# Two-layer cross-attention with expert feed-forward over 32 batches in fp32

A Trainium2 kernel in Tile, and a series of changes to it. Each change is traced through the code, then its result is given.

The first phase runs 32 batches through a software pipeline: in iteration `b` batch `b + 1` is projected and its score maxima are taken, batch `b` is exponentiated and multiplied with its values, and batch `b - 1` is projected out, normalised and gated. TensorE writes matmuls and transposes into the pools `ps_sc`, `ps_mx` and `ps_pp`, which take eight PSUM banks together, and VectorE and ScalarE evacuate them into SBUF. After `p1.close()` the second phase counts the first layer's top-2 choices into `cw`, then handles groups of four batches. The generator `front` does the first layer's experts, the masked attention and the second gate of group `g + 1`, step by step between the experts of group `g`. Pools hand out slots by tag, and accesses of one tile are ordered by the dependencies recorded as the code is traced.

## The inputs

The reference program's inputs, by name, type and shape:

~~~text
x: float32 [32, 112, 256]
ctx_1024: float32 [32, 375, 256]
mask_Bx1xS2_fk0: float32 [32, 1, 375]
L0_xattn_w_q: float32 [256, 256]
L0_xattn_w_kv: float32 [512, 256]
L0_xattn_w_out: float32 [256, 256]
L0_xattn_b_out: float32 [256]
L0_ffn_gate_w: float32 [8, 256]
L0_ffn_gate_b: float32 [8]
L0_ffn_expert_w: float32 [8, 256, 256]
L0_ffn_expert_b: float32 [8, 256]
L1_ffn_W1: float32 [8, 512, 256]
L1_ffn_b1: float32 [8, 512]
L1_ffn_W2: float32 [8, 256, 512]
L1_ffn_b2: float32 [8, 256]
L1_ffn_Wg: float32 [8, 256]
L1_ffn_bg: float32 [8]
~~~

## The kernel

This version passes the check below.

~~~python
from contextlib import ExitStack
import concourse.bass as bass
import concourse.tile as tile
from concourse import mybir
from concourse.masks import make_identity
from concourse._compat import with_exitstack
F32 = mybir.dt.float32
AF = mybir.ActivationFunctionType
ALU = mybir.AluOpType
AX = mybir.AxisListType
PSUM = bass.MemoryType.PSUM
B, S, D = 32, 112, 256
S2 = 375
NC3, CK = 3, 125
H, HD = 16, 16
E = 8
HID = 512
G = 4
NG = B // G
T = G * S
EPS = 1e-5
NEG = -1.0e9
BIG = 3.0e38
@with_exitstack
def tile_xattn_ffn_d2(
    ctx: ExitStack,
    tc: tile.TileContext,
    x: bass.AP,
    cx: bass.AP,
    cxT: bass.AP,
    mask: bass.AP,
    wqT: bass.AP,
    wkT: bass.AP,
    wvT: bass.AP,
    woT: bass.AP,
    bo: bass.AP,
    gw0: bass.AP,
    gb0: bass.AP,
    weT: bass.AP,
    beT: bass.AP,
    w1T: bass.AP,
    b1T: bass.AP,
    w2T: bass.AP,
    b2: bass.AP,
    gw1: bass.AP,
    gb1: bass.AP,
    out: bass.AP,
):
    nc = tc.nc
    P = 128
    const = ctx.enter_context(tc.tile_pool(name="const", bufs=1))
    keep = ctx.enter_context(tc.tile_pool(name="keep", bufs=1))
    small = ctx.enter_context(tc.tile_pool(name="small", bufs=4))
    ident = const.tile([P, P], F32, name="ident")
    make_identity(nc, ident)
    mhalf = const.tile([P, 1], F32, name="mhalf")
    nc.gpsimd.memset(mhalf, -0.5)
    e16 = const.tile([P, 1], F32, name="e16")
    nc.vector.tensor_reduce(
        e16, ident.rearrange("p (j r) -> p j r", r=32)[:, :, 16], AX.X, ALU.add
    )
    fall = const.tile([S, E], F32, name="fall")
    for e in range(E):
        nc.gpsimd.memset(fall[:, e : e + 1], float(E - e))
    we_sb = const.tile([P, E, 2, D], F32, name="we_sb")
    be_sb = const.tile([P, E, 2], F32, name="be_sb")
    b1_sb = const.tile([P, E, 4], F32, name="b1_sb")
    b2_sb = const.tile([E, D], F32, name="b2_sb")
    gw1_sb = const.tile([P, 2, E], F32, name="gw1_sb")
    gb1_sb = const.tile([S, E], F32, name="gb1_sb")
    def load_later_weights():
        nc.gpsimd.dma_start(we_sb, weT)
        nc.gpsimd.dma_start(be_sb, beT)
        nc.gpsimd.dma_start(b1_sb, b1T)
        nc.gpsimd.dma_start(b2_sb, b2)
        nc.gpsimd.dma_start(gw1_sb, gw1)
        nc.gpsimd.dma_start(gb1_sb, gb1.broadcast_to([S, E]))
    xs = [keep.tile([S, D], F32, name=f"xs_{b}") for b in range(B)]
    xnTg = [keep.tile([P, 2, G, S], F32, name=f"xnT_{g}") for g in range(NG)]
    gl0 = keep.tile([S, B, E], F32, name="gl0")
    def layernorm(dst, src):
        st = small.tile([S, 6], F32, name="ln_st")
        nc.vector.bn_stats(st, src)
        mv = small.tile([S, 2], F32, name="ln_mv")
        nc.vector.bn_aggr(mv, st)
        ve = small.tile([S, 1], F32, name="ln_ve")
        nc.vector.tensor_scalar(ve, mv[:, 1:2], EPS, None, ALU.add)
        rs = small.tile([S, 1], F32, name="ln_rs")
        nc.gpsimd.tensor_tensor(rs, ve, mhalf[:S], ALU.pow)
        nc.vector.tensor_scalar(dst, src, mv[:, 0:1], rs, ALU.subtract, ALU.mult)
    def top2(pool, gl, n):
        def wide(t):
            return t.unsqueeze(2).to_broadcast([S, n, E])
        fb = fall.unsqueeze(1).to_broadcast([S, n, E])
        cur, hots, tops = gl, [], []
        for r in range(2):
            m = pool.tile([S, n], F32, name=f"t2_m{r}")
            nc.vector.tensor_reduce(m, cur, AX.X, ALU.max)
            eq = pool.tile([S, n, E], F32, name=f"t2_eq{r}")
            nc.vector.tensor_tensor(eq, cur, wide(m), ALU.is_equal)
            nc.vector.tensor_tensor(eq, eq, fb, ALU.mult)
            mf = pool.tile([S, n], F32, name=f"t2_mf{r}")
            nc.vector.tensor_reduce(mf, eq, AX.X, ALU.max)
            oh = pool.tile([S, n, E], F32, name=f"t2_oh{r}")
            nc.vector.tensor_tensor(oh, eq, wide(mf), ALU.is_equal)
            hots.append(oh)
            tops.append(m)
            if r == 0:
                nxt = pool.tile([S, n, E], F32, name="t2_nxt")
                nc.vector.scalar_tensor_tensor(nxt, oh, -BIG, cur, ALU.mult, ALU.add)
                cur = nxt
        return hots, tops
    p1 = ExitStack()
    w1p = p1.enter_context(tc.tile_pool(name="w1p", bufs=1))
    ld = p1.enter_context(tc.tile_pool(name="ld", bufs=3))
    wk = p1.enter_context(tc.tile_pool(name="wk", bufs=2))
    xnp = p1.enter_context(tc.tile_pool(name="xnp", bufs=3))
    ptp = p1.enter_context(tc.tile_pool(name="ptp", bufs=10))
    ps_sc = p1.enter_context(tc.tile_pool(name="ps_sc", bufs=2, space=PSUM))
    ps_mx = p1.enter_context(tc.tile_pool(name="ps_mx", bufs=2, space=PSUM))
    ps_pp = p1.enter_context(tc.tile_pool(name="ps_pp", bufs=2, space=PSUM))
    wqp = w1p.tile([P, 2, H, 32], F32, name="wqp")
    wkp = w1p.tile([P, 2, H, 32], F32, name="wkp")
    wv_sb = w1p.tile([P, 2, D], F32, name="wv_sb")
    wo_sb = w1p.tile([P, 2, D], F32, name="wo_sb")
    bo_sb = w1p.tile([S, D], F32, name="bo_sb")
    gw0_sb = w1p.tile([P, 2, E], F32, name="gw0_sb")
    gb0_sb = w1p.tile([S, E], F32, name="gb0_sb")
    with tc.tile_pool(name="stage", bufs=2) as stage:
        for wp, src in ((wkp, wkT), (wqp, wqT)):
            ws = stage.tile([P, 2, D], F32, name="ws")
            nc.sync.dma_start(ws, src)
            nc.gpsimd.memset(wp, 0.0)
            for k in range(2):
                nc.vector.tensor_copy(
                    wp[:, k, :, 0:HD], ws[:, k, :].rearrange("p (h d) -> p h d", d=HD)
                )
    nc.gpsimd.dma_start(wv_sb, wvT)
    nc.gpsimd.dma_start(wo_sb, woT)
    nc.gpsimd.dma_start(bo_sb, bo.broadcast_to([S, D]))
    nc.gpsimd.dma_start(gw0_sb, gw0)
    nc.gpsimd.dma_start(gb0_sb, gb0.broadcast_to([S, E]))
    nms = [wk.tile([S, 4, 4, 32], F32, name=f"nm_{i}", bufs=1) for i in range(2)]
    for nm in nms:
        nc.gpsimd.memset(nm, 0.0)
    st1 = [dict() for _ in range(B)]
    def a_load(b):
        s = st1[b]
        s["cT"] = ld.tile([P, 2, S2], F32, name="cT")
        nc.sync.dma_start(s["cT"], cxT[b])
        s["x"] = ld.tile([S, D], F32, name="xt")
        nc.sync.dma_start(s["x"], x[b])
    def a_norm(b):
        s = st1[b]
        s["xn"] = xnp.tile([S, D], F32, name="xn")
        layernorm(s["xn"], s["x"])
        s["xb"] = wk.tile([S, D], F32, name="xb", bufs=4)
        nc.gpsimd.tensor_tensor(s["xb"], s["x"], bo_sb, ALU.add)
    def a_xT(b):
        s = st1[b]
        pt = ps_pp.tile([P, 512], F32, name="pp")
        for k in range(2):
            nc.tensor.transpose(
                pt[:, k * S : (k + 1) * S], s["xn"][:, k * P : (k + 1) * P], ident[:S, :S]
            )
        s["xnT"] = wk.tile([P, 2, S], F32, name="xnT")
        nc.vector.tensor_copy(s["xnT"].rearrange("p k t -> p (k t)"), pt[:, : 2 * S])
    def a_proj(b):
        s = st1[b]
        cT = s["cT"]
        s["kT"] = kT = wk.tile([P, 4, S2], F32, name="kT")
        for g in range(4):
            pk = ps_pp.tile([P, 512], F32, name="pp")
            for k in range(2):
                nc.tensor.matmul(
                    pk[:, :S2],
                    wkp[:, k, 4 * g : 4 * g + 4, :].rearrange("p h r -> p (h r)"),
                    cT[:, k, :],
                    start=(k == 0),
                    stop=(k == 1),
                )
            if g % 2 == 0:
                nc.scalar.activation(kT[:, g, :], pk[:, :S2], AF.Identity, bias=e16)
            else:
                nc.vector.tensor_scalar(kT[:, g, :], pk[:, :S2], e16, None, ALU.add)
        pq = ps_pp.tile([P, 512], F32, name="pp")
        for g in range(4):
            for k in range(2):
                nc.tensor.matmul(
                    pq[:, g * S : (g + 1) * S],
                    wqp[:, k, 4 * g : 4 * g + 4, :].rearrange("p h r -> p (h r)"),
                    s["xnT"][:, k, :],
                    start=(k == 0),
                    stop=(k == 1),
                )
        s["qT"] = qT = wk.tile([P, 4, S], F32, name="qT")
        nc.scalar.activation(
            qT.rearrange("p g t -> p (g t)"), pq[:, : 4 * S], AF.Copy, scale=HD**-0.5
        )
        s["va"] = va = wk.tile([CK, NC3, H, HD + 1], F32, name="va")
        nc.gpsimd.memset(va[:, :, :, HD : HD + 1], 1.0)
        for c in range(NC3):
            pv = ps_pp.tile([P, 512], F32, name="pp")
            for k in range(2):
                nc.tensor.matmul(
                    pv[:CK, :D],
                    cT[:, k, c * CK : (c + 1) * CK],
                    wv_sb[:, k, :],
                    start=(k == 0),
                    stop=(k == 1),
                )
            src = pv[:CK, :D].rearrange("p (h d) -> p h d", d=HD)
            if c == 1:
                nc.vector.tensor_copy(va[:, c, :, 0:HD], src)
            else:
                nc.scalar.copy(va[:, c, :, 0:HD], src)
    def a_max(b, h):
        s = st1[b]
        g, j = h // 4, h % 4
        r = slice(32 * j, 32 * j + 32)
        pm = ps_mx.tile([S, 512], F32, name="pm")
        nc.tensor.matmul(
            pm[:, :S2], s["qT"][r, g, :], s["kT"][r, g, :], start=True, stop=True
        )
        nc.vector.tensor_reduce(
            nms[b % 2][:, g, j, 16:17], pm[:, :S2], AX.X, ALU.max, negate=True
        )
    def a_qaug(b):
        s = st1[b]
        pn = ps_pp.tile([P, 512], F32, name="pp")
        for g in range(4):
            nc.tensor.matmul(
                pn[:, g * S : (g + 1) * S],
                nms[b % 2][:, g, :, :].rearrange("p j r -> p (j r)"),
                ident[:S, :S],
                start=True,
                stop=True,
            )
        s["qa"] = wk.tile([P, 4, S], F32, name="qa")
        nc.vector.tensor_tensor(
            s["qa"].rearrange("p g t -> p (g t)"),
            pn[:, : 4 * S],
            s["qT"].rearrange("p g t -> p (g t)"),
            ALU.add,
        )
    def a_exp(b, u):
        s = st1[b]
        c, jp = u // 2, u % 2
        psc = ps_sc.tile([CK, 2, 512], F32, name="psc")
        for g in range(4):
            for jj in range(2):
                j = 2 * jp + jj
                r = slice(32 * j, 32 * j + 32)
                nc.tensor.matmul(
                    psc[:, jj, g * S : (g + 1) * S],
                    s["kT"][r, g, c * CK : (c + 1) * CK],
                    s["qa"][r, g, :],
                    start=True,
                    stop=True,
                )
        pT = ptp.tile([CK, 2, 4 * S], F32, name="pT")
        nc.scalar.activation(pT, psc[:, :, : 4 * S], AF.Exp)
        s.setdefault("pT", {})[(c, jp)] = pT
    def a_pv(b):
        s = st1[b]
        po = ps_pp.tile([P, 512], F32, name="pp")
        w = HD + 1
        for h in range(H):
            g, j = h // 4, h % 4
            for c in range(NC3):
                nc.tensor.matmul(
                    po[:S, h * w : (h + 1) * w],
                    s["pT"][(c, j // 2)][:, j % 2, g * S : (g + 1) * S],
                    s["va"][:, c, h, :],
                    start=(c == 0),
                    stop=(c == NC3 - 1),
                )
        pov = po[:S, : H * w].rearrange("p (h d) -> p h d", d=w)
        ri = small.tile([S, H], F32, name="ri")
        nc.vector.reciprocal(ri, pov[:, :, HD])
        s["at"] = wk.tile([S, H, HD], F32, name="at")
        nc.vector.tensor_tensor(
            s["at"], pov[:, :, 0:HD], ri.unsqueeze(2).to_broadcast([S, H, HD]), ALU.mult
        )
    def a_atT(b):
        s = st1[b]
        pt = ps_pp.tile([P, 512], F32, name="pp")
        at = s["at"].rearrange("p h d -> p (h d)")
        for k in range(2):
            nc.tensor.transpose(
                pt[:, k * S : (k + 1) * S], at[:, k * P : (k + 1) * P], ident[:S, :S]
            )
        s["atT"] = wk.tile([P, 2, S], F32, name="atT")
        nc.scalar.copy(s["atT"].rearrange("p k t -> p (k t)"), pt[:, : 2 * S])
    def a_out(b):
        s = st1[b]
        po = ps_pp.tile([P, 512], F32, name="pp")
        for k in range(2):
            nc.tensor.matmul(
                po[:S, :D], s["atT"][:, k, :], wo_sb[:, k, :], start=(k == 0), stop=(k == 1)
            )
        nc.vector.tensor_tensor(xs[b], po[:S, :D], s["xb"], ALU.add)
        s["xn1"] = xnp.tile([S, D], F32, name="xn1")
        layernorm(s["xn1"], xs[b])
    def a_gate(b):
        s = st1[b]
        g, i = b // G, b % G
        pt = ps_pp.tile([P, 512], F32, name="pp")
        for k in range(2):
            nc.tensor.transpose(
                pt[:, k * S : (k + 1) * S], s["xn1"][:, k * P : (k + 1) * P], ident[:S, :S]
            )
        nc.scalar.copy(
            xnTg[g][:, :, i, :], pt[:, : 2 * S].rearrange("p (k t) -> p k t", t=S)
        )
    def a_logit(b):
        g, i = b // G, b % G
        pg = ps_pp.tile([P, 512], F32, name="pp")
        for k in range(2):
            nc.tensor.matmul(
                pg[:S, :E], xnTg[g][:, k, i, :], gw0_sb[:, k, :], start=(k == 0), stop=(k == 1)
            )
        nc.vector.tensor_tensor(gl0[:, b, :], pg[:S, :E], gb0_sb, ALU.add)
        st1[b].clear()
    for b in range(-1, B + 1):
        nxt, prv = b + 1, b - 1
        if b == -1:
            for q in range(2):
                a_load(q)
            a_norm(0)
        if b + 2 < B and b >= 0:
            a_load(b + 2)
        if b + 2 < B:
            a_norm(b + 2) if b >= 0 else a_norm(1)
        if b == 1:
            load_later_weights()
        if nxt < B:
            a_xT(nxt)
        if 0 <= prv:
            a_atT(prv)
        if nxt < B:
            a_proj(nxt)
        if 0 <= prv:
            a_out(prv)
        for u in range(6):
            if nxt < B:
                for h in range((16 * u + 5) // 6, (16 * (u + 1) + 5) // 6):
                    a_max(nxt, h)
            if 0 <= b < B:
                a_exp(b, u)
        if 0 <= prv:
            a_gate(prv)
        if 0 <= b < B:
            a_pv(b)
        if 0 <= prv:
            a_logit(prv)
        if nxt < B:
            a_qaug(nxt)
    p1.close()
    wts = ctx.enter_context(tc.tile_pool(name="wts", bufs=1))
    l2 = ctx.enter_context(tc.tile_pool(name="l2", bufs=2))
    ps_mm = ctx.enter_context(tc.tile_pool(name="ps_mm", bufs=3, space=PSUM))
    ps_y = ctx.enter_context(tc.tile_pool(name="ps_y", bufs=2, space=PSUM))
    ps_ms = ctx.enter_context(tc.tile_pool(name="ps_ms", bufs=3, space=PSUM))
    w1_sb, w2_sb = [], []
    st2 = [dict() for _ in range(B)]
    def load_keys(b):
        if b < B:
            st2[b]["cT"] = l2.tile([P, 2, S2], F32, name="cT2")
            nc.sync.dma_start(st2[b]["cT"], cxT[b])
            st2[b]["mk"] = l2.tile([S, S2], F32, name="mk")
            nc.sync.dma_start(st2[b]["mk"], mask[b].broadcast_to([S, S2]))
    def load_values(b):
        if b < B:
            st2[b]["c"] = l2.tile([CK, NC3, D], F32, name="cN")
            nc.sync.dma_start(st2[b]["c"], cx[b].rearrange("(c p) d -> p c d", p=CK))
    for b in range(2):
        load_keys(b)
    for b in range(2):
        load_values(b)
    for e in range(E):
        w1e = wts.tile([P, 2, HID], F32, name=f"w1_{e}")
        nc.sync.dma_start(w1e, w1T[:, e])
        w1_sb.append(w1e)
        w2e = wts.tile([P, 4, D], F32, name=f"w2_{e}")
        nc.sync.dma_start(w2e, w2T[:, e])
        w2_sb.append(w2e)
    cw = const.tile([P, E], F32, name="cw")
    cb = const.tile([P, E, 2], F32, name="cb")
    with tc.tile_pool(name="t2", bufs=1) as t2:
        ones = t2.tile([S, P], F32, name="ones")
        nc.gpsimd.memset(ones, 1.0)
        (oh1, oh2), _ = top2(t2, gl0, B)
        nc.vector.tensor_tensor(oh1, oh1, oh2, ALU.add)
        pc = ps_ms.tile([P, 512], F32, name="ms")
        nc.tensor.matmul(
            pc[:, : B * E], ones, oh1.rearrange("p b e -> p (b e)"), start=True, stop=True
        )
        nc.vector.tensor_reduce(
            cw, pc[:, : B * E].rearrange("p (b e) -> p e b", e=E), AX.X, ALU.add
        )
    nc.vector.tensor_scalar(cw, cw, 1.0 / (2 * B * S), None, ALU.mult)
    nc.vector.tensor_tensor(cb, be_sb, cw.unsqueeze(2).to_broadcast([P, E, 2]), ALU.mult)
    k2 = ctx.enter_context(tc.tile_pool(name="k2", bufs=2))
    tok = ctx.enter_context(tc.tile_pool(name="tok", bufs=4))
    grp = ctx.enter_context(tc.tile_pool(name="grp", bufs=2))
    def transposed(dst, src, scale=None):
        pt = ps_ms.tile([P, 512], F32, name="ms")
        for k in range(2):
            nc.tensor.transpose(
                pt[:, k * S : (k + 1) * S], src[:, k * P : (k + 1) * P], ident[:S, :S]
            )
        ptv = pt[:, : 2 * S].rearrange("p (k t) -> p k t", t=S)
        if scale is None:
            nc.scalar.copy(dst, ptv)
        else:
            nc.scalar.activation(dst, ptv, AF.Copy, scale=scale)
    def front(g, r):
        bs = [g * G + i for i in range(G)]
        xT = xnTg[g]
        acc = k2.tile([P, 2, T], F32, name="acc", bufs=1)
        for e in range(E):
            for hc in range(2):
                ph = ps_mm.tile([P, 512], F32, name="mm")
                for k in range(2):
                    nc.tensor.matmul(
                        ph[:, :T],
                        we_sb[:, e, k, hc * P : (hc + 1) * P],
                        xT[:, k, :, :].rearrange("p i t -> p (i t)"),
                        start=(k == 0),
                        stop=(k == 1),
                    )
                dst = acc[:, hc, :]
                if e:
                    dst = k2.tile([P, T], F32, name="rl")
                nc.scalar.activation(
                    dst, ph[:, :T], AF.Relu, bias=cb[:, e, hc : hc + 1], scale=cw[:, e : e + 1]
                )
                if e:
                    nc.vector.tensor_tensor(acc[:, hc, :], acc[:, hc, :], dst, ALU.add)
        yield
        for i, b in enumerate(bs):
            s = st2[b]
            pt = ps_ms.tile([P, 512], F32, name="ms")
            for hc in range(2):
                nc.tensor.transpose(
                    pt[:S, hc * P : (hc + 1) * P], acc[:, hc, i * S : (i + 1) * S], ident
                )
            nc.vector.tensor_tensor(xs[b], pt[:S, :D], xs[b], ALU.add)
            s["xn"] = tok.tile([S, D], F32, name="xn2")
            layernorm(s["xn"], xs[b])
        for pair in ((0, 1), (2, 3)):
            pb = [bs[i] for i in pair]
            yield
            for b in pb:
                s = st2[b]
                s["xnT"] = k2.tile([P, 2, S], F32, name="xn2T")
                transposed(s["xnT"], s["xn"], D**-0.5)
            for b in pb:
                s = st2[b]
                pl = ps_ms.tile([P, 512], F32, name="ms")
                for k in range(2):
                    nc.tensor.matmul(
                        pl[:S, :S2],
                        s["xnT"][:, k, :],
                        s["cT"][:, k, :],
                        start=(k == 0),
                        stop=(k == 1),
                    )
                s["p"] = pr = k2.tile([S, S2], F32, name="pr")
                nc.vector.scalar_tensor_tensor(pr, s["mk"], NEG, pl[:S, :S2], ALU.mult, ALU.add)
                nmx = small.tile([S, 1], F32, name="nmx")
                nc.vector.tensor_reduce(nmx, pr, AX.X, ALU.max, negate=True)
                sm = small.tile([S, 1], F32, name="sm")
                nc.scalar.activation(pr, pr, AF.Exp, bias=nmx, accum_out=sm)
                s["ri"] = small.tile([S, 1], F32, name="ri2")
                nc.vector.reciprocal(s["ri"], sm)
            for b in pb:
                load_keys(b + 2)
            yield
            for b in pb:
                s = st2[b]
                pt = ps_ms.tile([P, 512], F32, name="ms")
                for c in range(NC3):
                    nc.tensor.transpose(
                        pt[:CK, c * S : (c + 1) * S],
                        s["p"][:, c * CK : (c + 1) * CK],
                        ident[:S, :S],
                    )
                s["pT"] = k2.tile([CK, NC3, S], F32, name="pT2")
                nc.scalar.copy(s["pT"].rearrange("p c t -> p (c t)"), pt[:CK, : NC3 * S])
            for b in pb:
                s = st2[b]
                po = ps_ms.tile([P, 512], F32, name="ms")
                for c in range(NC3):
                    nc.tensor.matmul(
                        po[:S, :D],
                        s["pT"][:, c, :],
                        s["c"][:, c, :],
                        start=(c == 0),
                        stop=(c == NC3 - 1),
                    )
                nc.vector.scalar_tensor_tensor(
                    xs[b], po[:S, :D], s["ri"], xs[b], ALU.mult, ALU.add
                )
                s["xn"] = tok.tile([S, D], F32, name="xn3")
                layernorm(s["xn"], xs[b])
            for b in pb:
                load_values(b + 2)
        yield
        for i, b in enumerate(bs):
            transposed(xT[:, :, i, :], st2[b]["xn"])
            st2[b].clear()
        gl = grp.tile([S, G, E], F32, name="gl1")
        for i in range(G):
            pg = ps_ms.tile([P, 512], F32, name="ms")
            for k in range(2):
                nc.tensor.matmul(
                    pg[:S, :E], xT[:, k, i, :], gw1_sb[:, k, :], start=(k == 0), stop=(k == 1)
                )
            nc.vector.tensor_tensor(gl[:, i, :], pg[:S, :E], gb1_sb, ALU.add)
        (o1, o2), (m1, m2) = top2(grp, gl, G)
        wa = grp.tile([S, G], F32, name="wa")
        wb = grp.tile([S, G], F32, name="wb")
        nc.vector.tensor_tensor(wb, m2, m1, ALU.subtract)
        nc.scalar.activation(wb, wb, AF.Exp)
        nc.vector.tensor_scalar(wa, wb, 1.0, None, ALU.add)
        nc.vector.reciprocal(wa, wa)
        nc.vector.tensor_tensor(wb, wb, wa, ALU.mult)
        r["comb"] = comb = grp.tile([S, G, E], F32, name="comb")
        nc.vector.tensor_tensor(o1, o1, wa.unsqueeze(2).to_broadcast([S, G, E]), ALU.mult)
        nc.vector.tensor_tensor(o2, o2, wb.unsqueeze(2).to_broadcast([S, G, E]), ALU.mult)
        nc.vector.tensor_tensor(comb, o1, o2, ALU.add)
        yield
        cT = grp.tile([E, G, S], F32, name="combT")
        pt = ps_ms.tile([P, 512], F32, name="ms")
        for i in range(G):
            nc.tensor.matmul(
                pt[:E, i * S : (i + 1) * S], comb[:, i, :], ident[:S, :S], start=True, stop=True
            )
        nc.vector.tensor_copy(cT.rearrange("p i t -> p (i t)"), pt[:E, :T])
        for i, b in enumerate(bs):
            pb2 = ps_ms.tile([P, 512], F32, name="ms")
            nc.tensor.matmul(pb2[:S, :D], cT[:, i, :], b2_sb, start=True, stop=True)
            nc.vector.tensor_tensor(xs[b], pb2[:S, :D], xs[b], ALU.add)
    def experts(g, r):
        xT, comb, y = xnTg[g], r["comb"], xs[g * G : g * G + G]
        def hidden(e):
            hT = grp.tile([P, 4, T], F32, name="hT")
            for hc in range(4):
                ph = ps_mm.tile([P, 512], F32, name="mm")
                for k in range(2):
                    nc.tensor.matmul(
                        ph[:, :T],
                        w1_sb[e][:, k, hc * P : (hc + 1) * P],
                        xT[:, k, :, :].rearrange("p i t -> p (i t)"),
                        start=(k == 0),
                        stop=(k == 1),
                    )
                bias = b1_sb[:, e, hc : hc + 1]
                if hc == 3:
                    nc.vector.tensor_scalar(hT[:, hc, :], ph[:, :T], bias, 0.0, ALU.add, ALU.max)
                else:
                    nc.scalar.activation(hT[:, hc, :], ph[:, :T], AF.Relu, bias=bias)
            return hT
        hT = hidden(0)
        for e in range(E):
            hN = hidden(e + 1) if e + 1 < E else None
            for i in range(G):
                py = ps_y.tile([S, 512], F32, name="py")
                for hc in range(4):
                    nc.tensor.matmul(
                        py[:, :D],
                        hT[:, hc, i * S : (i + 1) * S],
                        w2_sb[e][:, hc, :],
                        start=(hc == 0),
                        stop=(hc == 3),
                    )
                nc.vector.scalar_tensor_tensor(
                    y[i], py[:, :D], comb[:, i, e : e + 1], y[i], ALU.mult, ALU.add
                )
            hT = hN
            yield
        for i in range(G):
            nc.gpsimd.dma_start(out[g * G + i], y[i])
    cur = {}
    for _ in front(0, cur):
        pass
    for g in range(NG):
        new = {}
        work = front(g + 1, new) if g + 1 < NG else iter(())
        for _ in experts(g, cur):
            next(work, None)
        for _ in work:
            pass
        cur = new
def kernel(**inputs):
    import numpy as _np
    import concourse.bacc as _bacc
    import concourse.tile as _tile
    from concourse import mybir as _mybir
    from concourse.bass_utils import run_bass_kernel_spmd as _run
    a = {k: _np.asarray(v) for k, v in inputs.items()}
    def rows(w):
        n, k = w.shape
        return w.T.reshape(k // 128, 128, n).transpose(1, 0, 2)
    def expert_rows(w):
        e, n, k = w.shape
        return w.transpose(0, 2, 1).reshape(e, k // 128, 128, n).transpose(2, 0, 1, 3)
    def expert_cols(v):
        e, n = v.shape
        return v.reshape(e, n // 128, 128).transpose(2, 0, 1)
    c = a["ctx_1024"]
    wkv = a["L0_xattn_w_kv"]
    laid = {
        "x": a["x"],
        "cx": c,
        "cxT": c.transpose(0, 2, 1).reshape(B, 2, 128, S2).transpose(0, 2, 1, 3),
        "mask": a["mask_Bx1xS2_fk0"],
        "wqT": rows(a["L0_xattn_w_q"]),
        "wkT": rows(wkv[:D]),
        "wvT": rows(wkv[D:]),
        "woT": rows(a["L0_xattn_w_out"]),
        "bo": a["L0_xattn_b_out"].reshape(1, D),
        "gw0": rows(a["L0_ffn_gate_w"]),
        "gb0": a["L0_ffn_gate_b"].reshape(1, E),
        "weT": expert_rows(a["L0_ffn_expert_w"]),
        "beT": expert_cols(a["L0_ffn_expert_b"]),
        "w1T": expert_rows(a["L1_ffn_W1"]),
        "b1T": expert_cols(a["L1_ffn_b1"]),
        "w2T": expert_rows(a["L1_ffn_W2"]),
        "b2": a["L1_ffn_b2"],
        "gw1": rows(a["L1_ffn_Wg"]),
        "gb1": a["L1_ffn_bg"].reshape(1, E),
    }
    nc = _bacc.Bacc("TRN2", target_bir_lowering=False, num_devices=1)
    arrays, args = {}, []
    for name, v in laid.items():
        v = _np.ascontiguousarray(v)
        arrays[f"in_{name}_dram"] = v
        args.append(
            nc.dram_tensor(
                f"in_{name}_dram", v.shape, _mybir.dt.from_np(v.dtype), kind="ExternalInput"
            ).ap()
        )
    args.append(nc.dram_tensor("out_0_dram", (B, S, D), F32, kind="ExternalOutput").ap())
    with _tile.TileContext(nc) as tc:
        tile_xattn_ffn_d2(tc, *args)
    r = _run(nc, [arrays], core_ids=[0])
    return r.results[0]["out_0_dram"]
~~~

## The check

Each version is built for the chip and then run in the instruction-level simulator with its race detector on. The run must end, and the outputs must be finite and agree with the reference within bounds. A version can fail by a data race (a PSUM bank conflict among them), a semaphore race, a deadlock, NaN or inf, wrong values, a read of memory that it has not written, or a refusal by the build. The simulator fills memory that was never written with NaN and refuses most reads of bytes that still belong to an earlier tile. Tile gives a tile its slot at its first write; tiles of one tag take their slots in the order in which the code first writes them, while other ready work may be reordered; a deadlock over slots is found when the kernel is built.

## Change 1, to the kernel above

~~~diff
--- before.py
+++ after.py
@@ -143,6 +143,10 @@
     nms = [wk.tile([S, 4, 4, 32], F32, name=f"nm_{i}", bufs=1) for i in range(2)]
     for nm in nms:
         nc.gpsimd.memset(nm, 0.0)
+    vas = [wk.tile([CK, NC3, H, 32], F32, name=f"va_{i}", bufs=1) for i in range(2)]
+    for va in vas:
+        nc.gpsimd.memset(va, 0.0)
+        nc.gpsimd.memset(va[:, :, :, HD : HD + 1], 1.0)
     st1 = [dict() for _ in range(B)]
     def a_load(b):
         s = st1[b]
@@ -197,8 +201,7 @@
         nc.scalar.activation(
             qT.rearrange("p g t -> p (g t)"), pq[:, : 4 * S], AF.Copy, scale=HD**-0.5
         )
-        s["va"] = va = wk.tile([CK, NC3, H, HD + 1], F32, name="va")
-        nc.gpsimd.memset(va[:, :, :, HD : HD + 1], 1.0)
+        va = vas[b % 2]
         for c in range(NC3):
             pv = ps_pp.tile([P, 512], F32, name="pp")
             for k in range(2):
@@ -264,18 +267,26 @@
     def a_pv(b):
         s = st1[b]
         po = ps_pp.tile([P, 512], F32, name="pp")
-        w = HD + 1
-        for h in range(H):
-            g, j = h // 4, h % 4
+        for g in range(4):
             for c in range(NC3):
-                nc.tensor.matmul(
-                    po[:S, h * w : (h + 1) * w],
-                    s["pT"][(c, j // 2)][:, j % 2, g * S : (g + 1) * S],
-                    s["va"][:, c, h, :],
-                    start=(c == 0),
-                    stop=(c == NC3 - 1),
-                )
-        pov = po[:S, : H * w].rearrange("p (h d) -> p h d", d=w)
+                for j in range(4):
+                    nc.tensor.matmul(
+                        po[32 * j : 32 * j + 32, g * S : (g + 1) * S],
+                        vas[b % 2][:, c, 4 * g + j, :],
+                        s["pT"][(c, j // 2)][:, j % 2, g * S : (g + 1) * S],
+                        start=(c == 0),
+                        stop=(c == NC3 - 1),
+                    )
+        s["oT"] = wk.tile([P, 4 * S], F32, name="oT")
+        nc.scalar.copy(s["oT"], po[:, : 4 * S])
+    def a_div(b):
+        s = st1[b]
+        po = ps_pp.tile([P, 512], F32, name="pp")
+        for g in range(4):
+            nc.tensor.transpose(
+                po[:S, g * P : (g + 1) * P], s["oT"][:, g * S : (g + 1) * S], ident
+            )
+        pov = po[:S, :].rearrange("p (h d) -> p h d", d=32)
         ri = small.tile([S, H], F32, name="ri")
         nc.vector.reciprocal(ri, pov[:, :, HD])
         s["at"] = wk.tile([S, H, HD], F32, name="at")
@@ -337,17 +348,19 @@
         if nxt < B:
             a_xT(nxt)
         if 0 <= prv:
-            a_atT(prv)
+            a_div(prv)
         if nxt < B:
             a_proj(nxt)
         if 0 <= prv:
-            a_out(prv)
+            a_atT(prv)
         for u in range(6):
             if nxt < B:
                 for h in range((16 * u + 5) // 6, (16 * (u + 1) + 5) // 6):
                     a_max(nxt, h)
             if 0 <= b < B:
                 a_exp(b, u)
+            if u == 1 and 0 <= prv:
+                a_out(prv)
         if 0 <= prv:
             a_gate(prv)
         if 0 <= b < B:
~~~

The change computes the attention output transposed, in 32-row blocks from two persistent `vas` buffers, adds `a_div` to turn it back and divide, and calls `a_out` inside the unit loop. Two things are to be checked: whether each accumulation group in `po` keeps its partial sums while its bank takes other `start` matmuls, and whether `a_proj` refills `vas[b % 2]` only after `a_pv` has read it.

The 48 matmuls of `a_pv` run in the order `g`, `c`, `j`. For a fixed `j` all writes go to partitions `32 * j : 32 * j + 32`, one quadrant, at columns `g * S : (g + 1) * S`. In that quadrant the matmuls `c` = 0, 1, 2 of one `g` all precede the `start` of the next `g`. The Trainium skill's page "PSUM — Partial Sum Buffer" states that a first matmul clears the written-bits of its bank in the quadrants it writes and leaves the data. Starts of other `j` touch other quadrants, and the next `g` clears bits only of a sum that has its three terms.

`va = vas[b % 2]` in `a_proj(nxt)` picks the buffer of batch `nxt - 2`, which is `prv`. `a_pv(prv)` stands near the end of the preceding iteration, so the copies into `va[:, c, :, 0:HD]` wait for its reads, and `a_pv(b)` uses the other parity. Column 16 keeps 1.0, so after `a_div` column `g * P + 32 * j + 16` is the sum of head `4 * g + j`.

Verdict: it passes the check.

Result: the version passed the check.

## Change 2, to the kernel above

~~~diff
--- before.py
+++ after.py
@@ -432,12 +432,14 @@
                     )
                 dst = acc[:, hc, :]
                 if e:
-                    dst = k2.tile([P, T], F32, name="rl")
+                    dst = k2.tile([P, T], F32, name="rl", bufs=3)
                 nc.scalar.activation(
                     dst, ph[:, :T], AF.Relu, bias=cb[:, e, hc : hc + 1], scale=cw[:, e : e + 1]
                 )
                 if e:
                     nc.vector.tensor_tensor(acc[:, hc, :], acc[:, hc, :], dst, ALU.add)
+            if e == 3:
+                yield
         yield
         for i, b in enumerate(bs):
             s = st2[b]
~~~

The change gives the tag `rl` three slots instead of two and adds a `yield` after the fourth expert in `front`. Two things are to be checked: whether `front(g + 1, new)`, with its added step, still finishes before `experts` takes `new` as `cur`, and whether the third `rl` slot fits in SBUF beside `wts`, `l2`, `tok` and `grp`.

`front` had seven yields: one after the expert loop, two in each of two pairs, one before the transposes of `xn3`, and one before `combT`. `if e == 3:` adds an eighth. `experts` yields once per `e`, so `next(work, None)` is called eight times and stops at the yield after `r["comb"]` is set. The remaining section, which adds the `b2_sb` products to `xs[b]`, is run by `for _ in work:`, which stands before `cur = new`. The next `experts` therefore starts behind a finished `front`. Across the new yield `acc` keeps its sum in its own single slot.

In bytes per partition, tiles rounded up to 32, `const` takes 18,400, `keep` 62,464, `small` 1,152, `wts` 65,536, `l2` 15,168, `tok` 8,192 and `grp` 20,096. `k2` takes 14,656, and the third `rl` of 448 floats adds 1,792. The total is 207,456, or 202.6 KiB. The Trainium skill's page "SBUF — State Buffer" gives about 208 KiB usable, so every pool finds its space.

Verdict: it passes the check.

Result: the version passed the check.

## Change 3, to the kernel above

~~~diff
--- before.py
+++ after.py
@@ -348,6 +348,8 @@
                     a_max(nxt, h)
             if 0 <= b < B:
                 a_exp(b, u)
+            if u == 1 and 0 <= prv:
+                a_out(prv)
         if 0 <= prv:
             a_gate(prv)
         if 0 <= b < B:
~~~

The change adds a call of `a_out(prv)` after the second unit of the loop and keeps the call before the loop. Two things are to be checked: whether `atT` and `xb` of `prv` still hold their slots and values at the second call, and whether `xs[prv]` and the `xn1` that `a_gate` reads are right after both calls, with three `xn1` slots.

`xb` has four slots, and `a_norm` fills batch `b + 2` in iteration `b`. The live tiles are then those of `b - 1` to `b + 2`; batch `b + 3` takes the slot of `b - 1` one iteration later, after both calls. `atT` has two slots and gets one tile per iteration, so the slot of `prv` passes on two iterations later. `st1[b].clear()` runs in `a_logit(prv)`, behind the unit loop. Both operands are unchanged at the second call.

`nc.vector.tensor_tensor(xs[b], po[:S, :D], s["xb"], ALU.add)` overwrites `xs[prv]` without reading it, so the second call stores the same sum, ordered after the first `layernorm` has read that tile. Each call makes a new `xn1`, and `s["xn1"]` names the second when `a_gate` reads it. With two tiles per batch on three slots, a batch's first `xn1` follows the tile that `a_gate` read two batches earlier, and its second follows the preceding batch's first, last touched by its own `layernorm`. Both accesses come earlier in program order, so each slot is free in time.

Verdict: it passes the check.

Result: the version passed the check.
